# A change to a kernel

A Trainium2 kernel in raw Bass. Each change is traced through the code before it is run; then its result is given, and at the end why.

## The inputs

The reference program's inputs, by name, type and shape:

~~~text
x: float32 [8, 256, 1024]
ctx_4096: float32 [8, 256, 1024]
L0_attn_q_weight: float32 [1024, 1024]
L0_attn_q_scale: float32 [1024]
L0_attn_k_weight: float32 [256, 1024]
L0_attn_k_scale: float32 [256]
L0_attn_v_weight: float32 [256, 1024]
L0_attn_v_scale: float32 [256]
L0_attn_o_weight: float32 [1024, 1024]
L0_attn_o_scale: float32 [1024]
L0_xattn_Wq_d: float32 [1024, 128]
L0_xattn_W_qk: float32 [128, 1024]
L0_xattn_Wkv_d: float32 [1024, 64]
L0_xattn_Wv_u: float32 [64, 1024]
L0_ffn_U1: float32 [1024, 256]
L0_ffn_V1: float32 [256, 5504]
L0_ffn_U2: float32 [2752, 256]
L0_ffn_V2: float32 [256, 1024]
L0_ffn_b1: float32 [5504]
L0_ffn_b2: float32 [1024]
~~~

## The kernel

This version passes the check below. Parts that the changes do not touch are left out, as marked.

~~~python
from contextlib import ExitStack
import concourse.bass as bass
from concourse import mybir
F32 = mybir.dt.float32
F32R = mybir.dt.float32r
F16 = mybir.dt.float16
ALU = mybir.AluOpType
ACT = mybir.ActivationFunctionType
AX = mybir.AxisListType
BATCH, SEQ, D = 8, 256, 1024
P = 128
TOK = BATCH * SEQ
KB = D // P
GT = 512
NG = TOK // GT
TILES = GT // P
GB = GT // SEQ
QT = SEQ // P
HEADS, KV_HEADS = 32, 8
HD = D // HEADS
REP = HEADS // KV_HEADS
KVD = KV_HEADS * HD
KT = KVD // P
UH = GB * REP
HP = REP // 2
SUB = 3 * HD
XH, XD = 16, 64
XPAIRS = XH // 2
LQ = 128
XUH = GB * 2
INTER, RANK = 2752, 256
RB = RANK // P
FB = (INTER + P - 1) // P
FLAST = INTER - (FB - 1) * P
CB = 4
CHUNKS = (FB + CB - 1) // CB
LN_EPS = 1e-5
SIGN_EPS = 1e-8
PASSES = ((0, 0), (0, 1), (1, 0))
AHEAD = 3
LEAD = 2 * UH
Q_STACKS = 4
GROUP_HEADS = KV_HEADS * UH
SELF_UNITS = NG * KV_HEADS
SELF_HEADS = SELF_UNITS * UH
ON_SCALAR = (1, 3, 5, 7)
PT_RING, FOLD_RING = 8, 4
QB, VB, OB = KB, KB + KT, KB + 2 * KT
NSC = OB + KB
def attention_order(first, heads, side, lead):
    order = []
    for n in range(AHEAD):
        order.append(("score", first + n))
    order.append(("exp", first))
    for piece in lead:
        order += piece
    rest, finish = [], []
    for n in range(heads + 1):
        if n + AHEAD < heads:
# ... lines 60 to 66 left out
        rest = []
        for piece in side.get(n, []):
            order.append(piece[0])
            rest += piece[1:]
        if finish:
            order += finish.pop(0)
        if n >= 1:
            m = n - 1
            if m % 2 == 1:
                order.append(("values", (first + m) // 2))
            if m % XUH == XUH - 1:
                unit = (first + m) // XUH
                order.append(("xend", unit))
                finish += [[("xcopy", unit)], [("xfin", unit), ("xfin_out", unit)]]
    late = rest
    for f in finish:
        late = late + f
    return order, late
def self_order():
    order = [("scales",), ("scales_out",)]
# ... lines 87 to 104 left out
        if k:
            order += items[k - 1][1]
        for _ in range(load_at.get(k, 0)):
            order.append(loads.pop(0))
    order += [("ones",)] + signs(3) + loads + [("wload", 5)]
    q_parts = lambda g, tq: [[("q", g, tq, c)] + ([("q_out", g, tq)] if c == KB - 1 else []) for c in range(KB)]
    key = lambda g, kt: [("k", g, kt), ("k_out", g, kt)]
    value = lambda g, i: [("v", g, i), ("v_out", g, i)]
    o_parts = lambda g, i: [[("o", g, i, 0)], [("o", g, i, 1), ("o_out", g, i)]]
    top = lambda U: [("top", U), ("top_out", U)]
    score = lambda g, i: ("pre", g * GROUP_HEADS + i)
    order += key(0, 0)
    for part in q_parts(0, 0):
        order += part
    order += [("row_v", 0), ("row_v_out", 0)] + value(0, 0) + value(0, 1)
    for c, part in enumerate(q_parts(0, 1)):
        order += part + [score(0, c)]
    order += flip_sign(3) + key(0, 1) + top(0) + signs(4) + [("wload", OB)]
    for c, part in enumerate(q_parts(0, 2)):
        order += part + [score(0, UH + c)]
    for part in q_parts(0, 3):
        order += part
    order += flip_sign(4)
    for g in range(NG):
        side = {}
        def put(i, *piece, side=side):
            side.setdefault(i, []).extend(piece)
        if g:
            for i in range(2 * TILES - 4, 2 * TILES):
                for part in o_parts(g - 1, i):
                    put(2 * (i - 4), *part)
        for tq in range(4, KB):
            for c, part in enumerate(q_parts(g, tq)):
                put((tq - 4) * UH + 2 + c, *part)
        if g == 0:
            for tq, at in ((5, 1), (6, 9), (7, 17)):
                put(at, *signs(tq))
                put(at + 4, *flip_sign(tq))
                if tq < 7:
                    put(at + 1, ("wload", tq + 1))
            for i, at in enumerate((3, 13, 21, 41, 44, 48, 52, 56)):
                put(at, ("abs", OB + i))
                put(at + 1, ("sign", OB + i))
                put(at + 3, *flip_sign(OB + i))
            for i, at in ((1, 6), (2, 14), (3, 36), (4, 38), (5, 42), (6, 46), (7, 49)):
                put(at, ("wload", OB + i))
        if g + 1 < NG:
            for m, at in enumerate((7, 15, 23, 31) if g else (15, 20, 24, 31)):
                put(at, ("load", "x", g + 1, m))
                put(at + 5, ("norm", "x", g + 1, m))
            for m in range(TILES):
                for h in range(2):
                    put(34 + 2 * m + h, *turn("x", g + 1, m, h))
            chunks = [part for tq in range(3) for part in q_parts(g + 1, tq)]
            for c, part in enumerate(chunks):
                put(43 + c * 21 // len(chunks), *part)
        put(55, ("o_load", g, 0))
        put(57, ("o_load", g, 1))
        late = []
        for i in range(GROUP_HEADS + 8):
            step = []
            if i < GROUP_HEADS:
                step.append(("tile", g * GROUP_HEADS + i))
            if i + LEAD < GROUP_HEADS:
                step.append(score(g, i + LEAD))
            if i % UH == 1 and i // UH + 1 < KV_HEADS:
                step += top(g * KV_HEADS + i // UH + 1)
            step += side.get(i, [])
            s = (g * GROUP_HEADS + i - 5) // 4
            if i >= 5 and (i - 5) % 4 == 0 and i - 5 < GROUP_HEADS + 4:
                if i >= 9:
                    step += [("sums", s - 1)] + ([("finish", (s - 1) // GB)] if (s - 1) % GB else [])
                if i - 5 < GROUP_HEADS:
                    step += [("mix", s)] + ([("mix_out", s // GB)] if s % GB else [])
            if i < GROUP_HEADS:
                order += step
            elif step:
                late.append(step)
        if g == 0:
            order += [("row_o", 0), ("row_o_out", 0), ("row_o", 1), ("row_o_out", 1)]
        if g + 1 < NG:
            n = g + 1
            order += key(n, 0) + late[0] + key(n, 1) + late[1] + value(n, 0) + value(n, 1)
            stream = [part for i in range(4) for part in o_parts(g, i)]
            for c in range(UH):
                order += [score(n, 2 * c), score(n, 2 * c + 1)] + stream[c]
                if c == 3:
                    order += top(n * KV_HEADS) + [("o_load", g, 2)]
            order.append(("o_load", g, 3))
            for part in q_parts(n, 3):
                order += part
        else:
            for step in late:
                order += step
            for i in range(2 * TILES):
                for part in o_parts(g, i):
                    order += part
                if i in (1, 3):
                    order.append(("o_load", g, i // 2 + 2))
                if i < 3:
                    order.append(("load", "y", 0, i))
                elif i < 6:
                    order.append(("norm", "y", 0, i - 3))
    return order
def cross_order():
    tile = lambda g, t: ("y", g, t) if t < TILES else ("c", g, t - TILES)
    load = lambda g, t: ("load", *tile(g, t))
    turn = lambda g, t, h: [("turn", *tile(g, t), h), ("split", *tile(g, t), h)]
    whole = lambda *piece: [piece, (piece[0] + "_out", *piece[1:])]
    order = []
    for i, t in enumerate((0, 1, 2, 4, 5, 3, 6, 7)):
        order += turn(0, t, 0) + turn(0, t, 1)
        if i < 5:
            order.append(load(0, i + 3))
        if i == 2:
            order += [("raw_load",), ("norm", "y", 0, 3)]
        if i >= 4:
            order.append(("raw_split", i - 4))
        if i == 6:
            order += whole("lowq", 0)
    order += [("xg_load", 0, j) for j in range(XPAIRS)]
    late = []
    for g in range(NG):
        if g:
            order += whole("lowq", g)
        order += late + whole("xq", g, 0) + whole("xq", g, 1) + whole("lowkv", g)
        if g == 0:
            order += [load(1, t) for t in range(3)]
        for i in range(5):
            order += whole("vup", g, i)
        side = {}
        for j in range(XPAIRS):
            if g + 1 < NG:
                side[j * XUH] = [turn(g + 1, j, 0)]
                if j + 1 < TILES:
                    side[j * XUH].append([("norm", "y", g + 1, j + 1)])
                side[j * XUH + 3] = [turn(g + 1, j, 1)]
                if j + 3 < 2 * TILES:
                    side[j * XUH + 3].append([load(g + 1, j + 3)])
            if j + 2 < XPAIRS:
                side[j * XUH + 1] = [whole("xq", g, j + 2)]
        lead = [whole("vup", g, i) for i in range(5, 2 * TILES)]
# ... lines 247 to 251 left out
        if g + 1 == NG:
            for j in range(TILES):
                side.setdefault((3 + j) * XUH, []).append([("load", "z", 0, j)])
            for j in range(TILES):
                side.setdefault((4 + j) * XUH, []).append([("norm", "z", 0, j)])
        body, late = attention_order(g * XPAIRS * XUH, XPAIRS * XUH, side, lead)
        order += body
    return order + late
def ffn_order():
    turn = lambda g, i: [("turn", "z", g, i // 2, i % 2), ("split", "z", g, i // 2, i % 2)]
    order = [("u1_load", 0), ("u2_zero",)]
# ... lines 263 to 277 left out
    for g in range(NG):
# ... lines 279 to 284 left out
        if g + 1 < NG:
            for i, f in enumerate((5, 6, 7, 11)):
                plan[f].append([("load", "z", g + 1, i)])
                plan[f + 1].append([("norm", "z", g + 1, i)])
# ... lines 289 to 301 left out
        for f in range(FB):
# ... lines 303 to 307 left out
            order.append(("gu", g, f))
            order += [piece[0] for piece in plan[f]]
            if f:
                order.append(("z", g, f - 1))
            for piece in plan[f]:
                order += piece[1:]
        order += [("z", g, FB - 1), ("z_out", g)]
    for i in range(2 * TILES):
        order += [("y", NG - 1, i), ("y_out", NG - 1, i)]
    return order
ORDER = self_order() + [("phase", 2)] + cross_order() + [("phase", 3)] + ffn_order()
BANKED = {"scales": "scales_out", "sturn": "sevac", "turn": "split", "row_v": "row_v_out", "row_o": "row_o_out",
# ... lines 320 to 322 left out
CHUNKED = ("q", "o", "down")
def bank_uses():
    free, count, out = [(0, None), (1, None)], [0, 0], {}
    back = {v: k for k, v in BANKED.items()}
    for step in ORDER:
        if step[0] in BANKED and not (step[0] in CHUNKED and step[-1]):
            b, giver = free.pop(0)
            key = step[1:-1] if step[0] in CHUNKED else step[1:]
            out[(BANKED[step[0]], *key)] = (b, count[b], giver)
            count[b] += 1
        elif step[0] in back:
            free.append((out[step][0], step))
    return out
def ordinals(*kinds):
    return {step: i for i, step in enumerate(s for s in ORDER if s[0] in kinds)}
def row_buffers():
    out, before, last, count = {}, {}, {}, {"xin": 0, "xres": 0}
    for step in ORDER:
# ... lines 341 to 345 left out
        elif step[0] in ("o_load", "v2_load") or step == ("u1_load", 0):
# ... lines 347 to 355 left out
        before[step] = last.get((ring, b))
        last[ring, b] = step
    return out, before
BANK_USE = bank_uses()
ROWS, ROWS_BEFORE = row_buffers()
SPLIT = ordinals("split")
NORM = ordinals("norm")
SIGN = ordinals("sign")
EVAC_SIGN = ordinals("sevac")
STACK = ordinals("k_out", "q_out")
XSTACK = ordinals("xq_out")
STORES = {}
# ... lines 368 to 372 left out
class Port:
    def __init__(self, eng):
        self.eng, self.met = eng, {}
    def wait_ge(self, sem, value):
        if self.met.get(id(sem), 0) < value:
            self.eng.wait_ge(sem, value)
            self.met[id(sem)] = value
def as_f32(a):
    return a.bitcast(F32) if a.dtype == F32R else a
def build_program(nc, x, ctx_in, wq, qs, wk, ks, wv, vs, wo, os_, wq_d, w_qk, wkv_d, wv_u,
                  u1, v1, u2, v2, b1, b2, out):
    ctx = ExitStack()
    def sb(name, shape, dt, where=ctx):
        return where.enter_context(nc.sbuf_tensor(name, shape, dt))
    def semaphore(name):
        return ctx.enter_context(nc.semaphore(name))
    x1 = nc.dram_tensor("x1_scratch", [TOK, D], F32, kind="Internal").ap()
    x2 = nc.dram_tensor("x2_scratch", [TOK, D], F32, kind="Internal").ap()
# ... lines 391 to 421 left out
    OT = [sb("attnT_hi", [P, KB, GT], F16, mem), sb("attnT_lo", [P, KB, GT], F16, mem)]
    neg_top = [sb(f"neg_top{i}", [P, REP, GB, QT], F32, mem) for i in range(2)]
    top_rows = [sb(f"top_rows{i}", [REP * GB * QT, 2, P], F32R, mem) for i in range(2)]
    fold = [sb(f"fold{i}", [P, GT], F32, mem) for i in range(FOLD_RING)]
    sum_cols = sb("sum_cols", [P, GT], F32, mem)
    recip = sb("recip_cols", [P, GT // 32], F32, mem)
    R_sb = sb("recip_rows", [P, GT], F32, mem)
    OTs_self = sb("attnT_raw", [P, GT], F32, mem)
    OTn = sb("attnT", [P, GT], F32, mem)
    mem.close()
    PT = wide[0:PT_RING]
    prob, probT = wide[0:3], wide[3:9]
    mem = ExitStack()
    actT = {ph: [sb(f"actT_hi{i}", [P, KB, GT], F32R, mem), sb(f"actT_lo{i}", [P, KB, GT], F32R, mem)]
            for i, ph in enumerate("yc")}
    wqd = [sb(f"wq_down_{n}", [P, KB, LQ], F32R, mem) for n in ("hi", "lo")]
    wqk = [sb(f"w_qk_{n}", [P, XH * XD], F32R, mem) for n in ("hi", "lo")]
# ... lines 439 to 468 left out
    bank = [ctx.enter_context(nc.psum_tensor(f"bank{i}", [P, GT], F32)) for i in range(8)]
# ... lines 470 to 472 left out
    names = ("consts scale_landed scale_mixed scale_cols abs chan mean_dve sign sign_set diag row_set "
             "row_copied ln_stat ln_pow ln_done split_hi split_lo stack_hi stack_lo v_set "
             "v_norm ones_set pre_scored pre_maxed top_hi top_lo tiled tile_exped folded mixed mix_copied summed sum_turned "
             "recip recip_set attn_out attn_hi attn_lo o_dve scored maxed exped flipped valued "
             "raw_qd raw_kvd raw_qk raw_vu raw_hi raw_lo cq_hi cq_lo ckv_hi ckv_lo xstack_hi xstack_lo "
             "xv_dve xv_act xrecip xcopied xnormed xadded "
             "u2_zero b1_zero b1_landed b1_set b2_landed u1_hi u1_lo p_hi p_lo v2_hi v2_lo "
             "iw_zero iw_hi iw_lo dw_hi dw_lo gate_up silu inner inner_hi inner_lo z_done z_hi z_lo y_dve").split()
    sem = {n: semaphore(n) for n in names}
    proj_full = [semaphore(f"proj{i}_full") for i in range(2)]
    evacuated = [semaphore(f"turned{i}_evacuated") for i in range(2)]
    landed = {"xin": [semaphore(f"xin{i}_landed") for i in range(3)],
              "xres": [semaphore(f"x_res{i}_landed") for i in range(2)]}
    stored = [semaphore(f"x_res{i}_stored") for i in range(2)]
    top_stacked = [semaphore(f"top_rows{i}_stacked") for i in range(2)]
    stacked = [semaphore(f"hi_lo{i}_stacked") for i in range(2)]
    xstacked = [semaphore(f"xhi_lo{i}_stacked") for i in range(2)]
    xg_landed = [semaphore(f"x_group{j}_landed") for j in range(XPAIRS)]
    x2_stored = [semaphore(f"x2_stored{j}") for j in range(XPAIRS)]
    iw_landed = [semaphore(f"inner_weights{c}_landed") for c in range(CHUNKS)]
    last_stored = [semaphore(f"last_out_stored{m}") for m in range(TILES)]
    def bank_of(*out_step):
        b, use, _ = BANK_USE[out_step]
        return proj[b], proj_full[b], use
# ... lines 497 to 503 left out
        if kind in ("row_v_out", "row_o_out"):
            return sem["row_copied"], 1 if kind == "row_v_out" else at[0] + 2
        if kind in ("k_out", "q_out"):
# ... lines 507 to 528 left out
    def bank_free(e, *out_step):
        giver = BANK_USE[out_step][2]
        if giver:
            e.wait_ge(*copied_out(*giver))
    def row_of(*load_step):
        ring, b, use = ROWS[load_step]
        return row_tile[ring][b], landed[ring][b], 16 * (use + 1)
    def released(load):
        if load[0] == "wload":
            return sem["sign"], SIGN["sign", load[1]] + 1
        if load[0] == "load":
            _, full, use = bank_of("split", *load[1:], 1)
            return full, use + 1
        if load[0] == "u1_load":
            return sem["u1_lo"], load[1] + 1
        if load[0] == "v2_load":
            return sem["v2_lo"], load[1] + 1
        return stored[ROWS[load][1]], 16 * STORES[load]
    def x1_ready(e, g):
        for m in range(TILES):
            e.wait_ge(*released(("o_load", g, m)))
    def turned_into(ph):
        return hT if ph == "x" else hT3 if ph == "z" else actT[ph]
    def group_turned(e, ph, g):
        e.wait_ge(sem["split_lo"], max(SPLIT["split", ph, g, m, 1] for m in range(TILES)) + 1)
    def turned_free(e, ph, g):
        if g:
            last_use = {"x": ("q_out", g - 1, KV_HEADS - 1), "y": ("lowq_out", g - 1), "c": ("lowkv_out", g - 1),
                        "z": ("down_out", g - 1, RB - 1)}[ph]
            _, full, use = bank_of(*last_use)
            e.wait_ge(full, use + 1)
    def x_sums_of(n):
        b, r = divmod(n % XUH, 2)
        return [row_sums[n // XUH % 3][:, b * QT + a, r:r + 1] for a in range(QT)]
    def head_of(n):
        U, i = divmod(n, UH)
        return (*divmod(U, KV_HEADS), *divmod(i, REP))
    def weight_rows(idx):
        if idx < VB:
            tile = rows(wq, idx) if idx < QB else rows(wk, idx - QB)
            return tile.rearrange("(i d) n -> d i n", d=HD)
        if idx < OB:
            return rows(wv, idx - VB)
        return rows(wo, idx - OB)
    def sign_home(idx):
        return sWo[:, :, (idx - OB) * P:(idx - OB + 1) * P] if idx >= OB else sW[:, :, idx * P:(idx + 1) * P]
    def inner_gu(f, n):
        return v1_all[:, :, :, f * P:f * P + n].rearrange("p r s n -> p s r n")
    ROW_FIRST = {"v": (VB, KT), "o": (OB, KB)}
    row_numbers = {("v", 0): 0, ("o", 0): 1, ("o", 1): 2}
    diag_first = {("v", 0): 0, ("o", 0): KT, ("o", 1): KT + 4}
    def tensor_program(e):
        pe = e.eng
        for kind, *at in ORDER:
# ... lines 583 to 660 left out
            elif kind == "pre":
                n = at[0]
                g, tq, b, r = head_of(n)
                U = n // UH
# ... lines 665 to 674 left out
            elif kind == "top":
                U = at[0]
                J, full, use = bank_of("top_out", U)
                e.wait_ge(sem["pre_maxed"], (U + 1) * UH)
                bank_free(e, "top_out", U)
                pe.transpose(J[0:REP * GB * QT, 0:P], neg_top[U % 2][:, :, :, :].rearrange("p r b a -> p (r b a)"),
                             ident[:, :]).then_inc(full, 1)
            elif kind == "tile":
# ... lines 683 to 693 left out
            elif kind == "mix":
                s = at[0]
                U, b = divmod(s, GB)
                g, tq = divmod(U, KV_HEADS)
                e.wait_ge(sem["v_set"], 2 * (g + 1))
                e.wait_ge(sem["tile_exped"], 4 * s + 4)
                if b == 0:
                    e.wait_ge(sem["mix_copied"], U)
                for kt in range(QT):
                    for r in range(REP):
# ... lines 704 to 707 left out
                t.then_inc(sem["mixed"], 1)
            elif kind == "sums":
                s = at[0]
                U, b = divmod(s, GB)
                e.wait_ge(sem["consts"], 4)
                e.wait_ge(sem["folded"], 2 * s + 2)
# ... lines 714 to 720 left out
            elif kind == "score":
                n = at[0]
                U = n // XUH
                g, j = divmod(U, XPAIRS)
                b, r = divmod(n % XUH, 2)
                S = scores[n % 3]
# ... lines 727 to 748 left out
            elif kind == "values":
                s = at[0]
                U, b = divmod(s, GB)
                g, j = divmod(U, XPAIRS)
                e.wait_ge(sem["xv_dve"], 4 * (g + 1))
# ... lines 754 to 765 left out
            elif kind == "o":
# ... lines 767 to 769 left out
                if c == 0:
                    e.wait_ge(sem["sign_set"], NSC)
                    e.wait_ge(sem["attn_lo"], KV_HEADS * (g + 1))
                    bank_free(e, "o_out", g, i)
                for tq in range(4 * c, 4 * c + 4):
# ... lines 775 to 792 left out
            elif kind == "xq":
# ... lines 794 to 797 left out
                bank_free(e, "xq_out", g, j)
                for n, (wp, ap) in enumerate(PASSES):
                    t = pe.matmul(J[:, :], wqk[wp][:, j * P:(j + 1) * P], cq[:, ap, :], start=n == 0, stop=n == 2)
                t.then_inc(full, 1)
# ... lines 802 to 812 left out
            elif kind == "xfin":
                U = at[0]
# ... lines 815 to 838 left out
            elif kind == "gu":
                g, f = at
                W = g * FB + f
                e.wait_ge(sem["iw_lo"], W + 1)
                e.wait_ge(sem["p_lo"], RB * (g + 1))
                for s in range(2):
                    G = bank[(2 * W + s) % 4]
# ... lines 846 to 852 left out
            elif kind == "z":
                g, f = at
                W = g * FB + f
# ... lines 856 to 877 left out
    def scalar_program(e):
        act = e.eng
        for kind, *at in ORDER:
# ... lines 881 to 914 left out
            elif kind == "top_out":
                U = at[0]
                J, full, use = bank_of("top_out", U)
                e.wait_ge(full, use + 1)
                if U > 1:
                    e.wait_ge(top_stacked[U % 2], 32 * (U // 2))
                act.activation(top_rows[U % 2][:, 0, :], J[0:REP * GB * QT, 0:P], ACT.Copy).then_inc(sem["top_hi"], 1)
            elif kind == "tile":
                m = at[0]
# ... lines 924 to 928 left out
            elif kind == "mix_out":
                U = at[0]
                e.wait_ge(sem["mixed"], GB * (U + 1))
                if U:
                    e.wait_ge(sem["attn_out"], U)
                act.activation(OTs_self[:, :], mixed[:, :], ACT.Copy).then_inc(sem["mix_copied"], 1)
            elif kind == "exp":
                n = at[0]
                U = n // XUH
# ... lines 938 to 941 left out
                if n > 2:
                    e.wait_ge(sem["flipped"], n - 2)
                for a, total in enumerate(x_sums_of(n)):
                    t = act.activation(Pb[:, a * SEQ:(a + 1) * SEQ], S[:, a * SEQ:(a + 1) * SEQ], ACT.Exp,
                                       bias=mx[:, a:a + 1], accum_out=total)
# ... lines 947 to 976 left out
            elif kind == "vup_out" and at[1] % 2:
# ... lines 978 to 980 left out
                if g:
                    e.wait_ge(sem["valued"], g * XPAIRS * GB)
                t = act.activation(xv[:, i // 2, GT:2 * GT], J[:, :], ACT.Copy)
                t.then_inc(sem["xv_act"], 1)
            elif kind == "xcopy":
                U = at[0]
                e.wait_ge(sem["valued"], (U + 1) * GB)
                if U > 1:
                    _, full, use = bank_of("xfin_out", U - 2)
# ... lines 990 to 1003 left out
            elif kind == "iw":
                g, f = at
                W = g * FB + f
# ... lines 1007 to 1013 left out
            elif kind == "dw":
                g, f = at
                W = g * FB + f
# ... lines 1017 to 1023 left out
            elif kind == "gu":
                g, f = at
                W = g * FB + f
# ... lines 1027 to 1044 left out
    def iw_total(c):
        return 16 * (3 if (c + 1) * CB * P <= INTER else 4)
    def phase_done(e, phase):
        if phase == 2:
            e.wait_ge(sem["attn_lo"], SELF_UNITS)
            e.wait_ge(sem["attn_out"], SELF_UNITS)
            e.wait_ge(sem["o_dve"], 2 * 2 * TILES * NG)
            e.wait_ge(sem["mixed"], SELF_UNITS * GB)
            e.wait_ge(sem["summed"], SELF_UNITS * GB)
        else:
            e.wait_ge(sem["xadded"], NG * XPAIRS)
            e.wait_ge(sem["xnormed"], NG * XPAIRS)
            for j in range(XPAIRS):
                e.wait_ge(x2_stored[j], 16 * NG)
    def vector_program(e):
        dve = e.eng
        for kind, *at in ORDER:
# ... lines 1062 to 1070 left out
            elif kind == "abs":
# ... lines 1072 to 1074 left out
                e.wait_ge(sem["abs"], k + 1)
                dve.tensor_scalar(s_mean[:, c], abs_sum[:, c], 1.0 / D, SIGN_EPS, ALU.mult, ALU.max).then_inc(
                    sem["mean_dve"], 1)
                e.wait_ge(sem["mean_dve"], k + 1)
                e.wait_ge(sem["scale_cols"], 1)
                dve.scalar_tensor_tensor(chan[:, c], s_mean[:, c], HD ** -0.5 if idx < QB else 1.0, sc[:, c],
                                         ALU.mult, ALU.mult).then_inc(sem["chan"], 1)
            elif kind == "sevac":
                J, full, use = bank_of("sevac", *at)
# ... lines 1084 to 1086 left out
            elif kind == "norm":
# ... lines 1088 to 1098 left out
                e.wait_ge(sem["ln_stat"], 3 * k + 2)
                dve.tensor_scalar(st[:, 12:13], st[:, 12:13], -1.0, None, ALU.mult)
                dve.tensor_scalar(st[:, 14:15], st[:, 13:14], LN_EPS, None, ALU.add).then_inc(sem["ln_stat"], 1)
            elif kind == "split":
# ... lines 1103 to 1108 left out
            elif kind in ("row_v", "row_o"):
                which = kind[-1]
                first, n = ROW_FIRST[which]
                for i in range(min(4, n)):
# ... lines 1113 to 1121 left out
                    dve.tensor_scalar(tmp[d % 2][:, 0:P], ident[:, :], chan[:, idx:idx + 1], None,
                                      ALU.mult).then_inc(sem["diag"], 1)
            elif kind in ("row_v_out", "row_o_out"):
                which = kind[4]
                J, full, use = bank_of(kind, *at)
                n = min(4, ROW_FIRST[which][1])
                e.wait_ge(full, use + 1)
                if which == "v":
                    v_row = row_scale["v"]
                    dve.tensor_copy(v_row[:, :], J[:, 0:n * P]).then_inc(sem["row_copied"], 1)
                    e.wait_ge(sem["row_copied"], 1)
                    dve.tensor_reduce(v_most[:, 0:1], v_row[:, :], AX.X, ALU.max,
                                      apply_absolute_value=True).then_inc(sem["v_norm"], 1)
                    e.wait_ge(sem["v_norm"], 1)
                    dve.tensor_scalar(v_most[:, 0:1], v_most[:, 0:1], 1e-30, None, ALU.max).then_inc(sem["v_norm"], 1)
                    e.wait_ge(sem["v_norm"], 2)
                    dve.reciprocal(v_most[:, 1:2], v_most[:, 0:1]).then_inc(sem["v_norm"], 1)
                    e.wait_ge(sem["v_norm"], 3)
                    dve.tensor_scalar(v_row[:, :], v_row[:, :], v_most[:, 1:2], None, ALU.mult).then_inc(
                        sem["v_norm"], 1)
                else:
                    e.wait_ge(sem["v_norm"], 2)
                    dve.tensor_scalar(row_scale["o"][:, at[0] * GT:at[0] * GT + n * P], J[:, 0:n * P],
                                      v_most[:, 0:1], None, ALU.mult).then_inc(sem["row_copied"], 1)
            elif kind in ("k_out", "q_out"):
                J, full, use = bank_of(kind, *at)
                s = STACK[(kind, *at)]
                idx = at[1] + (QB if kind == "k_out" else 0)
                b = hl[s % 2]
                e.wait_ge(sem["stack_hi"], s + 1)
                t = dve.scalar_tensor_tensor(b[:, 1, :], J[:, :], chan[:, idx:idx + 1], b[:, 0, :].bitcast(F32),
                                             ALU.mult, ALU.subtract)
                t.then_inc(sem["stack_lo"], 1)
            elif kind == "v_out":
                g, pair = at
                J, full, use = bank_of("v_out", g, pair)
                cvb = row_scale["v"][:, :].rearrange("p (o n) -> p o n", o=1).to_broadcast([P, 2, KVD])
                e.wait_ge(full, use + 1)
                e.wait_ge(sem["v_norm"], 4)
                if g:
                    e.wait_ge(sem["mixed"], g * KV_HEADS * GB)
                t = dve.tensor_tensor(vall[:, 2 * pair:2 * pair + 2, :], J[:, :].rearrange("p (o n) -> p o n", o=2),
                                      cvb, ALU.mult)
                t.then_inc(sem["v_set"], 1)
            elif kind == "ones":
                dve.memset(kst[SUB:SUB + 2, :, :].bitcast(F32), 1.0).then_inc(sem["ones_set"], 1)
            elif kind == "pre":
                n = at[0]
                g, tq, b, r = head_of(n)
                U = n // UH
                if n % UH == 0 and U > 1:
                    _, full, use = bank_of("top_out", U - 2)
                    e.wait_ge(full, use + 1)
                e.wait_ge(sem["pre_scored"], n + 1)
                dve.tensor_reduce(neg_top[U % 2][:, r, b, :], tops[n % 2][:, :].rearrange("p (a b) -> p a b", a=QT),
                                  AX.X, ALU.max, negate=True).then_inc(sem["pre_maxed"], 1)
            elif kind == "top_out":
                U = at[0]
                J, full, use = bank_of("top_out", U)
                a = top_rows[U % 2]
                e.wait_ge(sem["top_hi"], U + 1)
                dve.tensor_tensor(a[:, 1, :], J[0:REP * GB * QT, 0:P], a[:, 0, :].bitcast(F32),
                                  ALU.subtract).then_inc(sem["top_lo"], 1)
            elif kind == "finish":
                U = at[0]
                e.wait_ge(sem["summed"], GB * (U + 1))
                e.wait_ge(sem["recip"], U)
                dve.transpose(sum_cols[:, :], summed[:, :]).then_inc(sem["sum_turned"], 1)
                e.wait_ge(sem["sum_turned"], U + 1)
                e.wait_ge(sem["recip_set"], U)
                dve.reciprocal(recip[:, :], sum_cols[:, :].rearrange("p (a b) -> p a b", b=32)[:, :, 0]).then_inc(
                    sem["recip"], 1)
                e.wait_ge(sem["recip"], U + 1)
                e.wait_ge(sem["attn_out"], U)
                dve.transpose(R_sb[:, :].rearrange("p (a b) -> p a b", b=32),
                              recip[:, :].rearrange("p (a o) -> p a o", o=1).to_broadcast([P, GT // 32, 32])).then_inc(
                    sem["recip_set"], 1)
                e.wait_ge(sem["recip_set"], U + 1)
                e.wait_ge(sem["mix_copied"], U + 1)
                e.wait_ge(sem["attn_lo"], U)
                dve.tensor_tensor(OTn[:, :], OTs_self[:, :], R_sb[:, :], ALU.mult).then_inc(sem["attn_out"], 1)
            elif kind == "score":
                n = at[0]
                e.wait_ge(sem["scored"], n + 1)
                dve.tensor_reduce(neg_max[n % 4][:, 0:QT], scores[n % 3][:, :].rearrange("p (a b) -> p a b", a=QT),
                                  AX.X, ALU.max, negate=True).then_inc(sem["maxed"], 1)
            elif kind == "evac":
                n = at[0]
                if n % 8 not in ON_SCALAR:
                    e.wait_ge(sem["flipped"], n + 1)
                    if n > 5:
                        e.wait_ge(sem["valued"], (n - 6) // 2 + 1)
                    dve.tensor_copy(probT[n % 6][:, :], turned[n % 2][:, :]).then_inc(evacuated[n % 2], 1)
            elif kind == "o_out":
                g, i = at
                m, n = divmod(i, 2)
                j = g * 2 * TILES + i
                J, full, use = bank_of("o_out", g, i)
                buf, land, count = row_of("o_load", g, m)
                xs = buf[:, n * GT:(n + 1) * GT]
                y = tmp[j % 2]
                e.wait_ge(sem["row_copied"], 3)
                e.wait_ge(full, use + 1)
                if j > 1:
                    e.wait_ge(sem["o_dve"], 2 * (j - 1))
                t = dve.tensor_tensor(y[:, :], J[:, :], row_scale["o"][:, n * GT:(n + 1) * GT], ALU.mult)
                t.then_inc(sem["o_dve"], 1)
                e.wait_ge(sem["o_dve"], 2 * j + 1)
                e.wait_ge(land, count)
                dve.tensor_tensor(xs, xs, y[:, :], ALU.add).then_inc(sem["o_dve"], 1)
            elif kind == "phase":
                phase_done(e, at[0])
            elif kind == "raw_split":
                i = at[0]
                if i == 0:
                    e.wait_ge(sem["raw_hi"], 1)
                    dve.tensor_tensor(wqd[1][:, :, :], raw_qd, wqd[0][:, :, :].bitcast(F32),
                                      ALU.subtract).then_inc(sem["raw_lo"], 1)
                elif i == 1:
                    for c in range(2):
                        e.wait_ge(sem["raw_hi"], 2 + c)
                        dve.tensor_tensor(wkv[1][:, :, c, :], raw_kvd, wkv[0][:, :, c, :].bitcast(F32),
                                          ALU.subtract).then_inc(sem["raw_lo"], 1)
                elif i == 2:
                    e.wait_ge(sem["raw_hi"], 4)
                    dve.tensor_tensor(wqk[1][:, :], xg[:, 2, :], wqk[0][:, :].bitcast(F32),
                                      ALU.subtract).then_inc(sem["raw_lo"], 1)
                else:
                    e.wait_ge(sem["raw_hi"], 5)
                    dve.tensor_tensor(wvu[XD:P, :], xg[XD:P, 3, :], wvu[XD:P, :].bitcast(F32),
                                      ALU.subtract).then_inc(sem["raw_lo"], 1)
            elif kind in ("lowq_out", "lowkv_out"):
                g = at[0]
                J, full, use = bank_of(kind, g)
                a, hi, lo = (cq, "cq_hi", "cq_lo") if kind == "lowq_out" else (ckv[g % 2], "ckv_hi", "ckv_lo")
                e.wait_ge(sem[hi], g + 1)
                t = dve.tensor_tensor(a[:, 1, :], J[:, :], a[:, 0, :].bitcast(F32), ALU.subtract)
                t.then_inc(sem[lo], 1)
            elif kind == "xq_out":
                J, full, use = bank_of("xq_out", *at)
# ... lines 1262 to 1264 left out
                t = dve.scalar_tensor_tensor(b[:, 1, :], J[:, :], XD ** -0.5, b[:, 0, :].bitcast(F32),
                                             ALU.mult, ALU.subtract)
                t.then_inc(sem["xstack_lo"], 1)
            elif kind == "vup_out" and at[1] % 2 == 0:
# ... lines 1269 to 1271 left out
                if g:
                    e.wait_ge(sem["valued"], g * XPAIRS * GB)
                t = dve.tensor_copy(xv[:, i // 2, 0:GT], J[:, :])
                t.then_inc(sem["xv_dve"], 1)
            elif kind == "xend":
                U = at[0]
# ... lines 1278 to 1281 left out
            elif kind == "xfin_out":
                U = at[0]
# ... lines 1284 to 1289 left out
                t = dve.tensor_tensor(
                    heads4(tmp[U % 2][:, :]), heads4(J[:, :]),
                    xr[U % 2][:, :, :].rearrange("p a (r o) -> p a r o", o=1).to_broadcast([P, TILES, 2, XD]),
                    ALU.mult)
                t.then_inc(sem["xnormed"], 1)
            elif kind == "u1_split":
# ... lines 1296 to 1317 left out
            elif kind == "dw":
                g, f = at
                W = g * FB + f
# ... lines 1321 to 1323 left out
            elif kind == "gu":
                g, f = at
                W = g * FB + f
                a, b = inner[W % 2], inner_hl[W % 2]
                e.wait_ge(sem["gate_up"], 2 * W + 2)
                e.wait_ge(sem["silu"], W + 1)
                dve.scalar_tensor_tensor(a[:, :], bank[(2 * W + 1) % 4][:, :], b1c[:, FB + f:FB + f + 1], a[:, :],
                                         ALU.add, ALU.mult).then_inc(sem["inner"], 1)
                e.wait_ge(sem["inner_hi"], W + 1)
                dve.tensor_tensor(b[:, 1, :], a[:, :], b[:, 0, :].bitcast(F32), ALU.subtract).then_inc(
                    sem["inner_lo"], 1)
            elif kind == "z_out":
                g = at[0]
                for r in range(RB):
                    e.wait_ge(sem["z_hi"], RB * g + r + 1)
                    dve.tensor_tensor(zT[1][:, r, :], z_banks[r][:, :], zT[0][:, r, :].bitcast(F32),
                                      ALU.subtract).then_inc(sem["z_lo"], 1)
            elif kind == "y_out":
                g, i = at
                m, n = divmod(i, 2)
                j = g * 2 * TILES + i
                J, full, use = bank_of("y_out", g, i)
                buf, land, count = row_of("y_load", g, m)
                xs = buf[:, n * GT:(n + 1) * GT]
                e.wait_ge(land, count)
                e.wait_ge(sem["b2_landed"], 16)
                dve.tensor_tensor(xs, xs, b2_all[:, n * GT:(n + 1) * GT], ALU.add).then_inc(sem["y_dve"], 1)
                e.wait_ge(full, use + 1)
                e.wait_ge(sem["y_dve"], 2 * j + 1)
                t = dve.tensor_tensor(xs, J[:, :], xs, ALU.add)
                t.then_inc(sem["y_dve"], 1)
    def gpsimd_program(e):
        pool = e.eng
        pool.memset(ident[:, :], 0.0).then_inc(sem["consts"], 1)
        e.wait_ge(sem["consts"], 1)
        pool.affine_select(out=ident[:, :], in_=ident[:, :], compare_op=ALU.not_equal, fill=1.0, base=0,
                           pattern=[[-1, P]], channel_multiplier=1).then_inc(sem["consts"], 1)
        e.wait_ge(sem["consts"], 2)
        pool.tensor_copy(ident16[:, :], ident[:, :]).then_inc(sem["consts"], 1)
        pool.memset(ones[:, :], 1.0).then_inc(sem["consts"], 1)
        pool.memset(neg_half[:, :], -0.5).then_inc(sem["consts"], 1)
        for kind, *at in ORDER:
            if kind == "tile" and at[0] % 2:
                f = at[0] // 2
                e.wait_ge(sem["tile_exped"], 2 * f + 2)
                if f >= FOLD_RING:
                    e.wait_ge(sem["summed"], (f - FOLD_RING) // 2 + 1)
                pool.tensor_tensor(fold[f % FOLD_RING][:, :], PT[2 * f % PT_RING][:, :], PT[(2 * f + 1) % PT_RING][:, :],
                                   ALU.add).then_inc(sem["folded"], 1)
            elif kind == "norm":
                k = NORM[(kind, *at)]
                buf, land, count = row_of("load", *at)
                st = bn[k % 2]
                e.wait_ge(sem["ln_stat"], 3 * k + 3)
                e.wait_ge(sem["consts"], 5)
                pool.tensor_tensor(st[:, 15:16], st[:, 14:15], neg_half[:, :], ALU.pow).then_inc(sem["ln_pow"], 1)
                e.wait_ge(sem["ln_pow"], k + 1)
                pool.tensor_scalar(buf[:, :], buf[:, :], st[:, 12:13], st[:, 15:16], ALU.add, ALU.mult).then_inc(
                    sem["ln_done"], 1)
            elif kind == "finish":
                U = at[0]
                g, tq = divmod(U, KV_HEADS)
                e.wait_ge(sem["attn_out"], U + 1)
                if g and tq == 0:
                    _, full, use = bank_of("o_out", g - 1, 2 * TILES - 1)
                    e.wait_ge(full, use + 1)
                pool.tensor_scalar(OT[0][:, tq, :], OTn[:, :], 1.0, 0.0, ALU.mult, ALU.add).then_inc(
                    sem["attn_hi"], 1)
                e.wait_ge(sem["attn_hi"], U + 1)
                pool.tensor_tensor(OT[1][:, tq, :], OTn[:, :], OT[0][:, tq, :], ALU.subtract).then_inc(
                    sem["attn_lo"], 1)
            elif kind == "phase":
                phase_done(e, at[0])
            elif kind == "raw_split":
                i = at[0]
                if i == 0:
                    e.wait_ge(sem["raw_qd"], 16)
                    pool.tensor_scalar(wqd[0][:, :, :], raw_qd, 1.0, 0.0, ALU.mult, ALU.add).then_inc(sem["raw_hi"], 1)
                elif i == 1:
                    e.wait_ge(sem["raw_kvd"], 16)
                    for c in range(2):
                        pool.tensor_scalar(wkv[0][:, :, c, :], raw_kvd, 1.0, 0.0, ALU.mult, ALU.add).then_inc(
                            sem["raw_hi"], 1)
                elif i == 2:
                    e.wait_ge(sem["raw_qk"], 16)
                    pool.tensor_scalar(wqk[0][:, :], xg[:, 2, :], 1.0, 0.0, ALU.mult, ALU.add).then_inc(
                        sem["raw_hi"], 1)
                else:
                    e.wait_ge(sem["raw_vu"], 32)
                    pool.tensor_scalar(wvu[:, :], xg[:, 3, :], 1.0, 0.0, ALU.mult, ALU.add).then_inc(sem["raw_hi"], 1)
            elif kind == "xfin_out":
                U = at[0]
                g, j = divmod(U, XPAIRS)
                xs = xg[:, :, j * P:(j + 1) * P]
                e.wait_ge(sem["xnormed"], U + 1)
                e.wait_ge(xg_landed[j], 16 * (g + 1))
                pool.tensor_tensor(xs, xs, tmp[U % 2][:, :].rearrange("p (a n) -> p a n", a=TILES),
                                   ALU.add).then_inc(sem["xadded"], 1)
            elif kind == "u2_zero":
                pool.memset(u2_all[:, FB - 1, :], 0.0).then_inc(sem["u2_zero"], 1)
            elif kind == "b1_load":
                pool.memset(b1_rows[0:2 * FB, 0:P], 0.0).then_inc(sem["b1_zero"], 1)
            elif kind == "u1_split":
                i = at[0]
                buf, land, count = row_of("u1_load", i)
                e.wait_ge(land, count)
                pool.tensor_scalar(u1s[0][:, 4 * i:4 * i + 4, :], buf[:, :].rearrange("p (k n) -> p k n", k=4),
                                   1.0, 0.0, ALU.mult, ALU.add).then_inc(sem["u1_hi"], 1)
            elif kind == "iw":
                g, f = at
                W = g * FB + f
                n = P if f < FB - 1 else FLAST
                if n < P:
                    if W > 2:
                        e.wait_ge(sem["gate_up"], 2 * (W - 2))
                    for a in v1s[W % 3]:
                        pool.memset(a[:, :, :, :].bitcast(F32), 0.0).then_inc(sem["iw_zero"], 1)
                hi, lo = v1s[W % 3]
                e.wait_ge(sem["iw_hi"], W + 1)
                pool.tensor_tensor(lo[:, :, :, 0:n], inner_gu(f, n), hi[:, :, :, 0:n].bitcast(F32),
                                   ALU.subtract).then_inc(sem["iw_lo"], 1)
    def sync_program(e):
        sp = e.eng
        reload = []
        for kind, *at in ORDER:
# ... lines 1449 to 1480 left out
            elif kind == "k_out":
# ... lines 1482 to 1484 left out
                if g:
                    e.wait_ge(sem["tiled"], g * GROUP_HEADS)
                for part, homes in ((0, (0, 1)), (1, (2,))):
                    e.wait_ge(sem["stack_hi"] if part == 0 else sem["stack_lo"], s + 1)
# ... lines 1489 to 1491 left out
            elif kind == "q_out":
                g, tq = at
                U = g * KV_HEADS + tq
# ... lines 1495 to 1503 left out
            elif kind == "top_out":
                U = at[0]
# ... lines 1506 to 1541 left out
            elif kind == "xfin_out":
                U = at[0]
# ... lines 1544 to 1592 left out
        def _(eng):
            sync_program(Port(eng))
        @block.tensor
        def _(eng):
            tensor_program(Port(eng))
        @block.scalar
        def _(eng):
            scalar_program(Port(eng))
        @block.vector
        def _(eng):
            vector_program(Port(eng))
        @block.gpsimd
        def _(eng):
            gpsimd_program(Port(eng))
    ctx.close()
_INS = ["x", "ctx_4096", "L0_attn_q_weight", "L0_attn_q_scale", "L0_attn_k_weight", "L0_attn_k_scale",
# ... lines 1609 to 1611 left out
def kernel(**inputs):
# ... lines 1613 to 1617 left out
    for name in _INS:
# ... lines 1619 to 1622 left out
        args.append(nc.dram_tensor(f"in_{name}", a.shape, mybir.dt.from_np(a.dtype), kind="ExternalInput").ap())
    args.append(nc.dram_tensor("out", (TOK, D), F32, kind="ExternalOutput").ap())
# ... lines 1625 to 1628 left out
~~~

## The check

Each version is built for the chip and then run in the instruction-level simulator with its race detector on. The run must end, and the outputs must be finite and agree with the reference within bounds. A version can fail by a data race, a semaphore race, a deadlock, NaN or inf, wrong values, a read of memory that it has not written, or a refusal by the build. The simulator fills memory that was never written with NaN and refuses most reads of bytes that still belong to an earlier tile. The race detector takes semaphore waits and drains, with what follows from them, as order. Queue order serves between TensorE's matmuls and transposes, except in the row-tile case below; on another engine it does not order a compute instruction's write after an earlier compute instruction's read, whatever the distance. It also counts as data races, when nothing orders them, two engines on one PSUM bank and 32-partition quadrant, reads included; two matmuls from different row tiles of one tiling mode into one bank and quadrant; and two Pool instructions in which different Q7 cores both read or both write the same 16 partitions, the cores being counted from each operand's start partition. A wait on an engine's compute instruction covers its earlier compute instructions. Most reads of SBUF or PSUM bytes last written under another tensor's name are refused, padding included.

## Change 1, to the kernel above

~~~diff
--- before.py
+++ after.py
@@ -161,7 +161,8 @@
         put(55, ("o_load", g, 0))
         put(57, ("o_load", g, 1))
         late = []
-        for i in range(GROUP_HEADS + 8):
+        ends = {}
+        for i in range(GROUP_HEADS + 12):
             step = []
             if i < GROUP_HEADS:
                 step.append(("tile", g * GROUP_HEADS + i))
@@ -173,9 +174,14 @@
             s = (g * GROUP_HEADS + i - 5) // 4
             if i >= 5 and (i - 5) % 4 == 0 and i - 5 < GROUP_HEADS + 4:
                 if i >= 9:
-                    step += [("sums", s - 1)] + ([("finish", (s - 1) // GB)] if (s - 1) % GB else [])
+                    step.append(("sums", s - 1))
+                    if (s - 1) % GB:
+                        for k, piece in enumerate(("sum_turn", "recip_turn", "finish")):
+                            ends[i + 1 + k] = (piece, (s - 1) // GB)
                 if i - 5 < GROUP_HEADS:
                     step += [("mix", s)] + ([("mix_out", s // GB)] if s % GB else [])
+            if i in ends:
+                step.append(ends[i])
             if i < GROUP_HEADS:
                 order += step
             elif step:
@@ -184,7 +190,8 @@
             order += [("row_o", 0), ("row_o_out", 0), ("row_o", 1), ("row_o_out", 1)]
         if g + 1 < NG:
             n = g + 1
-            order += key(n, 0) + late[0] + key(n, 1) + late[1] + value(n, 0) + value(n, 1)
+            order += key(n, 0) + late[0] + late[1] + key(n, 1) + late[2] + late[3]
+            order += value(n, 0) + late[4] + value(n, 1) + late[5]
             stream = [part for i in range(4) for part in o_parts(g, i)]
             for c in range(UH):
                 order += [score(n, 2 * c), score(n, 2 * c + 1)] + stream[c]
@@ -1182,7 +1189,7 @@
                 e.wait_ge(sem["top_hi"], U + 1)
                 dve.tensor_tensor(a[:, 1, :], J[0:REP * GB * QT, 0:P], a[:, 0, :].bitcast(F32),
                                   ALU.subtract).then_inc(sem["top_lo"], 1)
-            elif kind == "finish":
+            elif kind == "sum_turn":
                 U = at[0]
                 e.wait_ge(sem["summed"], GB * (U + 1))
                 e.wait_ge(sem["recip"], U)
@@ -1191,15 +1198,13 @@
                 e.wait_ge(sem["recip_set"], U)
                 dve.reciprocal(recip[:, :], sum_cols[:, :].rearrange("p (a b) -> p a b", b=32)[:, :, 0]).then_inc(
                     sem["recip"], 1)
+            elif kind == "recip_turn":
+                U = at[0]
                 e.wait_ge(sem["recip"], U + 1)
                 e.wait_ge(sem["attn_out"], U)
                 dve.transpose(R_sb[:, :].rearrange("p (a b) -> p a b", b=32),
                               recip[:, :].rearrange("p (a o) -> p a o", o=1).to_broadcast([P, GT // 32, 32])).then_inc(
                     sem["recip_set"], 1)
-                e.wait_ge(sem["recip_set"], U + 1)
-                e.wait_ge(sem["mix_copied"], U + 1)
-                e.wait_ge(sem["attn_lo"], U)
-                dve.tensor_tensor(OTn[:, :], OTs_self[:, :], R_sb[:, :], ALU.mult).then_inc(sem["attn_out"], 1)
             elif kind == "score":
                 n = at[0]
                 e.wait_ge(sem["scored"], n + 1)
@@ -1383,6 +1388,10 @@
             elif kind == "finish":
                 U = at[0]
                 g, tq = divmod(U, KV_HEADS)
+                e.wait_ge(sem["recip_set"], U + 1)
+                e.wait_ge(sem["mix_copied"], U + 1)
+                e.wait_ge(sem["attn_lo"], U)
+                pool.tensor_tensor(OTn[:, :], OTs_self[:, :], R_sb[:, :], ALU.mult).then_inc(sem["attn_out"], 1)
                 e.wait_ge(sem["attn_out"], U + 1)
                 if g and tq == 0:
                     _, full, use = bank_of("o_out", g - 1, 2 * TILES - 1)
~~~

### Trace

1. Hunks in diff order.
   - `self_order` gains `ends = {}`, and its loop grows from `GROUP_HEADS + 8` to `GROUP_HEADS + 12` trips.
   - `("finish", U)` is replaced by three pieces, `sum_turn`, `recip_turn` and `finish`, placed one, two and three trips later.
   - The splice between groups uses `late[0]` to `late[5]` instead of `late[0]` and `late[1]`.
   - The DVE branch `finish` becomes `sum_turn` (writes `sum_cols`, `recip`) and `recip_turn` (writes `R_sb`). Its product into `OTn` and three waits go away.
   - The Pool branch `finish` gains those three waits and the product `OTn = OTs_self * R_sb`, which increments `attn_out`.

2. Trips by hand. UH = 2·4 = 8, GROUP_HEADS = 64, GB = 2.
   - At i=9, s−1 = 16g, which is even, so nothing is put in `ends`.
   - At i=13, s−1 = 16g+1: `ends[14]`, `ends[15]` and `ends[16]` take sum_turn, recip_turn and finish of U=8g.
   - Middle trip i=37: s−1 = 16g+7, U=8g+3, at 38, 39 and 40.
   - i=61: s−1 = 16g+13, U=8g+6, at 62, 63 and 64.
   - i=69: `i - 5` = 64 < 68, s−1 = 16g+15, U=8g+7, at 70, 71 and 72. All are below 76.
   - i=73 gives 68, not below 68, so no stray `sums`.
   - Eight units per group, each with its three pieces once.

3. Does `late` have exactly six entries? Non-empty trips from 64 on are:
   - 64: finish 8g+6
   - 65: sums 16g+14, mix 16g+15, mix_out 8g+7
   - 69: sums 16g+15
   - 70: sum_turn; 71: recip_turn; 72: finish 8g+7

   `side` keys end at 43+23·21//24 = 63 and 56+3 = 59, and `top` at i=65 or 73 fails `i // UH + 1 < KV_HEADS`. So there are six entries, and the splice uses each once, in order. The last group runs `for step in late`. No piece is lost or repeated, and the new loop names `k` and `piece` are read by no later line of that loop.

4. Do the new kinds upset the tables? `bank_uses` acts only on kinds in `BANKED` and their outputs; its dictionary is partly left out, but the diff does not add to it. `row_buffers` is also partly left out; the verdict does not rest on it. The printed engine branches compare names exactly, so `"recip_turn"` does not meet `"turn"`.

5. DVE `sum_turn`. `sum_cols` is rewritten after `e.wait_ge(sem["recip"], U)`, so the previous reciprocal has read it. The reciprocal waits `sum_turned` U+1 for its input, and `e.wait_ge(sem["recip_set"], U)` before overwriting `recip`, which the previous R_sb transpose read. All of these waits survive the cut. The PE's guard on `summed` lies in left-out lines, but `sum_turned`, `recip` and `recip_set` are still incremented once per unit by the same DVE instructions.

6. DVE `recip_turn`. It waits `recip` U+1 (its input) and `attn_out` U. For U=1 that is attn_out ≥ 1, the Pool product of unit 0, the reader of `R_sb`. The skill's Vector page warns that DVE's DRAIN does not make a same-engine read after write safe. Here `e.wait_ge(sem["recip"], U + 1)` stands between writer and reader, so a real wait orders them.

7. Pool `finish`. The product reads `R_sb` after `recip_set` U+1 and `OTs_self` after `mix_copied` U+1. It overwrites `OTn` after `attn_lo` U. The instruction counting attn_lo U is the subtraction of unit U−1, the last reader of `OTn`; that subtraction had itself waited `attn_hi` U, so the copy's read is finished too. The next Pool readers wait `attn_out` U+1, which the Trainium skill's GPSIMD page asks for where different cores are involved; here every operand starts at partition 0 anyway. All operands of the product are fp32 SBUF tiles [128, 512], so it needs no PSUM access.

8. Can ACT overwrite `OTs_self` too soon? `mix_out` waits `attn_out` U, now incremented when the Pool product of unit U−1 has finished. That is the reader. `attn_out` has one incrementing engine and every wait names a cumulative count, so no other increment can meet it.

9. Is there a waiting cycle, now that finish comes three trips later?
   - ACT mix_out of unit 1 is at i=17 and needs attn_out 1 from Pool at i=16.
   - Pool at 16 needs recip_set 1 from DVE at 15 and mix_copied 1 from ACT at 9.
   - DVE at 14 needs summed 2 from PE at 13, which needs folded 4, that is, tiles up to 7.
   - DVE recip_turn of unit 1 at 23 needs attn_out 1 from trip 16.
   - PE mix of unit 2 at i=21 needs mix_copied 2 from trip 17.

   Every wait points to an earlier entry of `ORDER`, and every engine walks `ORDER` forwards.

10. The tight spot at the group end: mix_out 8g+7 in `late[1]` waits attn_out 8g+7, met by finish 8g+6 in `late[0]`, just ahead. `late[2]` to `late[5]` follow in the order sums, sum_turn, recip_turn, finish. The fold ring is also safe: f=7 at tile 15 needs summed 2, from trip 13.

11. `o` of group g waits `attn_lo` 8(g+1). In the splice `stream` comes after `late[5]`; in the last group the `o_parts` follow all of `late`. The reverse guard, on `OT`, is Pool's wait on the `o_out` bank for item 7 of group g−1. That `o` is put at trip 6, before finish 8g at trip 16.

12. Did the removed DVE waits cover anything else? DVE loses early knowledge of `mix_copied` U+1 and `attn_lo` U. It now learns mix_copied U through attn_out U, one unit later.
    - `top_out` on DVE waits `top_hi`; `k_out` and `q_out` wait `stack_hi`; `v_out` waits `mixed`; `o_out` waits `o_dve` and its bank. Each names its own producer.
    - The `norm` and `split` lines are partly left out; nothing printed there leans on the removed waits.
    - ACT and Pool lose nothing: attn_out now follows recip_set, which covers DVE through `recip_turn`.

13. Phase 2 reuse of memory: `phase_done` waits `attn_lo` 32 and `attn_out` 32. The last Pool subtraction follows the product, which waited `recip_set` 32; that covers the last `sum_cols`, `recip` and `R_sb` accesses. `o_dve` covers later DVE work. The new Pool access to `OTn`, `OTs_self` and `R_sb` is inside this fence.

14. Weighing: no fault was found. The riskiest new access is Pool's read of `R_sb` against DVE's next transpose into it; `e.wait_ge(sem["attn_out"], U)` in `recip_turn` closes it, with `recip_set` U+1 on the other side. The arithmetic is the same fp32 product. The forecast is a pass, with a small remainder for an unseen wait that leaned on the old order.

Verdict before the run: it passes the check (chance of passing: 92 in 100).

### Result

The version passed the check. It also gave the right result on a Trainium2 chip.

## Why change 1 passed

A near version deadlocked:

~~~text
DeadlockException: Deadlock detected!
simulate(): machine quiescent with 7 timeline(s) still parked — deadlock:
  Core 0: PE waits for PL, PL waits for ACT, ACT waits for PE.
  Core 0: PE is stuck at I-2380 (EventSemaphore, just before kernel.py:782): attn_lo (Sem137) is 7 and must be >= 8. PL I-17118 (TensorTensor, kernel.py:1401) would add 1, but comes 18 instructions after I-17087, where PL is stuck; 21 more instructions would add to it.
[cut]
~~~

From that version to this one:

~~~diff
--- before.py
+++ after.py
@@ -191,5 +191,6 @@
         if g + 1 < NG:
             n = g + 1
-            order += key(n, 0) + late[0] + key(n, 1) + late[1] + late[2] + value(n, 0) + late[3] + value(n, 1) + late[4]
+            order += key(n, 0) + late[0] + late[1] + key(n, 1) + late[2] + late[3]
+            order += value(n, 0) + late[4] + value(n, 1) + late[5]
             stream = [part for i in range(4) for part in o_parts(g, i)]
             for c in range(UH):
~~~

It could most easily have broken at the group boundary. With `GROUP_HEADS + 12` trips, `late` holds six non-empty steps: trips 64, 65, 69, 70, 71 and 72. The last is `("finish", 8g+7)`. The splice lists them by index, so an omitted index silently drops its step; the passing line ends with `order += value(n, 0) + late[4] + value(n, 1) + late[5]`.

The near version stopped at `late[4]`, so for g = 0 to 2 the finish of unit 8g+7 never entered `ORDER`. Its message fits exactly. PE is stuck on `attn_lo` "is 7 and must be >= 8", which is the wait `KV_HEADS * (g + 1)` of the first `o` with g = 0. One Pool TensorTensor "would add 1" and "21 more" would follow: 22 = 7 + 7 + 8, the finishes left in groups 1, 2 and 3. Pool cannot reach the next one: Pool waits for ACT, ACT for PE. The message does not print the semaphores of those two links.

The deciding rule comes from the code: each unit's `finish` must appear once in `ORDER`, where Pool can reach it and meet its waits without the `o` pieces that count it. Inside a unit, the moved product stays ordered by `recip_set`, `mix_copied` and `attn_lo`, now waited on Pool.

The trace in hindsight. The forecast was right. Step 3 decided it, counting six `late` entries and matching them with six uses; steps 10 and 11 placed the last finish before `o`.

Step 9 is false in "Every wait points to an earlier entry of `ORDER`". Pool's fold f=6 at tile 13 waits `summed` (6−4)//2+1 = 2, raised by `sums` 1, appended later in trip 13. `finish` also waits `attn_out` U+1, raised in its own entry. Neither closes a cycle by its printed waits: `sums` 1 needs `consts` 4, raised before Pool's loop, and `folded` 4, reached at tile 7. Step 10 tested f=7, not this tighter f=6. Step 12's "Each names its own producer" does not hold for the `mixed` wait of `v_out`: `mixed` is raised by PE's `mix`, which itself waits for `v_set`, so that wait guards an overwrite; the inputs are covered by the bank's `full` and by `v_norm`.

Steps 4, 5 and 12 rested partly on left-out lines (`row_buffers`, the PE guard on `summed`, `norm` and `split`); the passing run settles those doubts for the simulator, and the chip gave the right result.

To carry over. When a change lengthens a schedule list that another line splices by fixed index, count the non-empty entries again and check that each is used once, before the wait that counts its increments.
